# A change to a kernel

A Trainium2 kernel in raw Bass for eight cores. Each change is traced through the code before it is run; then its result is given, and at the end why.

## The inputs

From the reference program:

~~~python
kernel_name = 'mk_xattn_seq_d2_seqx_r8_3f70e7'
~~~

The reference program's inputs, by name, type and shape, before any split over the cores:

~~~text
x: float32 [32, 64, 256]
ctx_1024: float32 [32, 64, 128]
pos_1xS: int32 [1, 64]
mask_BxS_ik0: int32 [32, 64]
L0_xattn_W_mem: float32 [256, 128]
L0_xattn_W_gate: float32 [256, 512]
L0_xattn_b_gate: float32 [256]
L0_xattn_norm_w: float32 [256]
L1_xattn_ln_in_w: float32 [256]
L1_xattn_ln_post_attn_w: float32 [256]
L1_xattn_ln_post_cross_w: float32 [256]
L1_xattn_v_qkv: float32 [256, 768]
L1_xattn_l_qkv: float32 [256, 768]
L1_xattn_v_dense: float32 [256, 256]
L1_xattn_l_dense: float32 [256, 256]
L1_xattn_cq_w: float32 [256, 128]
L1_xattn_ckv_w: float32 [128, 256]
L1_xattn_cdense_w: float32 [128, 256]
L1_xattn_v_gate: float32 [256, 688]
L1_xattn_v_up: float32 [256, 688]
L1_xattn_v_down: float32 [688, 256]
L1_xattn_l_gate: float32 [256, 688]
L1_xattn_l_up: float32 [256, 688]
L1_xattn_l_down: float32 [688, 256]
~~~

## The kernel

This version passes the check below. Parts that the changes do not touch are left out, as marked.

~~~python
from contextlib import ExitStack
import concourse.bass as bass
from concourse import mybir
F32 = mybir.dt.float32
F32R = mybir.dt.float32r
I32 = mybir.dt.int32
ALU = mybir.AluOpType
ACT = mybir.ActivationFunctionType
AX_X = mybir.AxisListType.X
P = 128
B, S, D, C = 32, 64, 256, 128
CORES = 8
TOK = B * S // CORES
NT = TOK // P
KD = D // P
E = 2
HEADS = 16
HD, CHD = D // HEADS, C // HEADS
PAIRS = HEADS // 2
INNER = 688
# ... lines 21 to 26 stand in the diff
MASKED = -1e30
VB, CVB = 2 * HD + 2, 2 * CHD + 2
GU = 2 * INNER
QKV = 3 * D
STAGE = 8 * P
RING = 5
EPS_COL = D
AT_LN = P + S + 8
AT_TRIG = AT_LN + 3 * KD
# ... lines 36 to 38 left out
def build_program(nc, a, out):
    with ExitStack() as ctx:
        def sb(name, shape, dt=F32):
            return ctx.enter_context(nc.sbuf_tensor(name, shape, dt))
        def sem(name):
            return ctx.enter_context(nc.semaphore(name))
        def sems(name, n):
            return [sem(f"{name}{k}") for k in range(n)]
        qkv_hi, qkv_lo = sb("qkv_hi", [P, KD, E, QKV], F32R), sb("qkv_lo", [P, KD, E, QKV], F32R)
        gu_hi, gu_lo = sb("gu_hi", [P, KD * E * GU], F32R), sb("gu_lo", [P, KD * E * GU], F32R)
        down_hi, down_lo = sb("down_hi", [P, UNITS, E * D], F32R), sb("down_lo", [P, UNITS, E * D], F32R)
        stage = sb("stage", [P, RING, STAGE])
        w_late = sb("w_late", [P, 2 * C + KD * C + 2 * D])
        fixed = sb("fixed", [P, FIXED])
        dense_hi, dense_lo = sb("dense_hi", [P, KD, E * D], F32R), sb("dense_lo", [P, KD, E * D], F32R)
        with (nc.sbuf_tensor("xw", [P, KD * C + KD * TOK + TOK], F32) as xw,
              nc.sbuf_tensor("w_gate_x", [P, KD * D], F32) as w_gate_x,
              nc.sbuf_tensor("w_l0", [P, 2 * C + KD * D + 2 * D], F32) as w_l0,
              nc.sbuf_tensor("q0", [P, TOK], F32) as q0,
              nc.sbuf_tensor("p0", [P, 2, P], F32) as p0,
              nc.sbuf_tensor("am", [P, TOK], F32) as am,
              nc.sbuf_tensor("b_hi", [1, D], F32R) as b_hi,
              nc.sbuf_tensor("b_lo", [1, D], F32R) as b_lo,
              nc.sbuf_tensor("norm0", [P, D], F32) as norm0):
            pass
        h = sb("h", [P, NT, INNER])
        h_hi, h_lo = sb("h_hi", [P, UNITS, TOK], F32R), sb("h_lo", [P, UNITS, TOK], F32R)
        t_hi, t_lo = sb("t_hi", [P, KD, E, TOK], F32R), sb("t_lo", [P, KD, E, TOK], F32R)
        f = sb("f", [P, NT, D + 1])
        res = sb("res", [P, NT, D + 1])
        sm = sb("sm", [P, NT, 2, 512])
        v_tok = sb("v_tok", [P, NT, D])
        q_t = sb("q_t", [P, NT, 2, P])
        kblk = sb("kblk", [P, NT, 2, 2, P])
        vblk = sb("vblk", [P, NT, 2, PAIRS, VB])
        ckblk = sb("ckblk", [P, 4, TOK])
        cvblk = sb("cvblk", [P, NT, 2, PAIRS, CVB])
        ctx_n = sb("ctx_n", [P, NT, D])
        ctx_hi, ctx_lo = sb("ctx_hi", [P, NT, KD, P], F32R), sb("ctx_lo", [P, NT, KD, P], F32R)
        mi_hi, mi_lo = sb("mi_hi", [P, NT, D], F32R), sb("mi_lo", [P, NT, D], F32R)
        x2_t = sb("x2_t", [P, NT, KD, P])
        cq_t = sb("cq_t", [P, NT, P])
        cctx_n = sb("cctx_n", [P, NT, C])
        cctx_t = sb("cctx_t", [P, NT, P])
        y = sb("y", [P, NT, D])
        diag = sb("diag", [P, NT, E, P], F32R)
        ident, causal, consts = fixed[:, 0:P], fixed[:, P:P + S], fixed[:, P + S:P + S + 8]
# ... lines 86 to 88 left out
        mask_in = fixed[:, AT_MASK:AT_MASK + 2 * NT].bitcast(I32).rearrange("p (n t) -> p n t", n=2)
# ... lines 90 to 93 left out
        mask_is1, pick, pick_half = sb("mask_is1", [P, 2, NT]), sb("pick", [P, E, NT]), sb("pick_half", [P, E, NT])
        pos_f, pos_neg = sb("pos_f", [S, S]), sb("pos_neg", [S, S])
        onehot = sb("onehot", [S, 2, S])
        trig, trig_s = sb("trig", [P, 2, HD]), sb("trig_s", [P, NT, 2, HD])
        top0, sum0 = sb("top0", [P, NT]), sb("sum0", [P, 2, NT])
        top = sb("top", [P, NT, 2, 8], F32R)
        inv = sb("inv", [P, NT, PAIRS, 2])
        mean_sq, rms = sb("mean_sq", [P, 4, NT]), sb("rms", [P, 4, NT])
        both, minus_half = sb("both", [P, NT]), sb("minus_half", [P, 1])
        idle = sb("idle", [P, 2 * P], F32R)
        ps = ctx.enter_context(nc.psum_tensor("ps", [P, 8, 512], F32))
# ... lines 105 to 109 left out
        w_ctx = w_l0[:, at_ctx:]
# ... lines 111 to 113 left out
        def SC(t, c):
            return 4 * t + c
        def G(t):
            return 4 * t + 2
        def H(t):
            return 4 * t + 3
        def strip_bank(t, j):
            return (SC(t, 0), SC(t, 1), G(t), H(t))[j]
        def half_banks(t, c):
            return ps[:, strip_bank(t, 2 * c):strip_bank(t, 2 * c) + 2, 0:2 * P]
        def part_bank(t, j):
            return (SC(t, 0), SC(t, 1), G(t))[j]
        def turned_bank(t, j):
            return (H(t), SC(t, 0), SC(t, 1))[j]
        GM, TRIG, XT, Q0 = SC(0, 1), SC(0, 1), SC(1, 1), H(1)
# ... lines 129 to 136 stand in the diff
            width = 2 * PARTS[j]
            at = KD * E * 2 * WIDE * j + (k * E + e) * width
            return w[:, at:at + width]
        chunks = [(a["w_qkv"][k, e], P, QKV, qkv_hi[:, k, e], qkv_lo[:, k, e]) for k in range(KD) for e in range(E)]
        DENSE_CHUNK = len(chunks)
        chunks += [(a["w_dense"], P, KD * E * D, dense_hi[:, :, :].rearrange("p k n -> p (k n)"),
                    dense_lo[:, :, :].rearrange("p k n -> p (k n)"))]
        GU_CHUNK = len(chunks)
        for j, width in enumerate(PARTS):
          for k in range(KD):
            at = KD * E * 2 * WIDE * j + k * E * 2 * width
            cols = slice(at, at + E * 2 * width)
            chunks.append((a["w_gu"][:, cols], P, cols.stop - cols.start, gu_hi[:, cols], gu_lo[:, cols]))
        DOWN_CHUNK = len(chunks)
        dh, dl = (w[:, 0:FULL].rearrange("p n c -> p (n c)") for w in (down_hi, down_lo))
# ... lines 152 to 158 stand in the diff
            return h[:, t, j * WIDE:j * WIDE + PARTS[j]]
        def part_count(t, j):
            return t * len(PARTS) + j + 1
# ... lines 162 to 171 stand in the diff
            sem(n) for n in "xw_in fixed_in gate_m_in c_tok_in gate_x_in b_in norm_in late_in".split())
        stored = sem("stored")
        raw_in, w_hi_r, w_lo_r = (sems(n, RING) for n in "raw_in w_hi_r w_lo_r".split())
        zeroed, filled, scale_r, cq_w_r = sem("zeroed"), sem("filled"), sem("scale_r"), sem("cq_w_r")
        pos_done, trig_mm, trig_r, gm_mm, gm_r = (sem(n) for n in "pos_done trig_mm trig_r gm_mm gm_r".split())
        mask_set, is1, pick_v, picks, half_r, diag_r = (
            sem(n) for n in "mask_set is1 pick_v picks half_r diag_r".split())
        ck_mm, ck_r, cv_r = sem("ck_mm"), sem("ck_r"), sem("cv_r")
# ... lines 180 to 187 stand in the diff
        trigs_r, rope_parts, q_rope, k_rope, qt_mm, kt_mm, qt_r, kb_r = (
            sem(n) for n in "trigs_r rope_parts q_rope k_rope qt_mm kt_mm qt_r kb_r".split())
        s_mm, top_r, low_r, exp_r, pt_mm, pt_r = (sems(n, 2) for n in "s_mm top_r low_r exp_r pt_mm pt_r".split())
        pv_mm, inv_r, ctx_r = sems("pv_mm", 2), sems("inv_r", 2), sems("ctx_r", 2)
        ctxt_mm, ctx_hi_r, ctx_lo_r, dense_mm, x2_v, x2_r = (
            sem(n) for n in "ctxt_mm ctx_hi_r ctx_lo_r dense_mm x2_v x2_r".split())
        x2t_mm, x2t_r, cq_mm, cq_r = sem("x2t_mm"), sem("x2t_r"), sem("cq_mm"), sem("cq_r")
        cctxt_mm, cctxt_r, cd_mm, x3_r = sem("cctxt_mm"), sem("cctxt_r"), sem("cd_mm"), sem("x3_r")
        mi_r, mi_hi_r, mi_lo_r, mit_hi_mm, mit_lo_mm, mit_hi_r, mit_lo_r = (
            sem(n) for n in "mi_r mi_hi_r mi_lo_r mit_hi_mm mit_lo_mm mit_hi_r mit_lo_r".split())
        gu_mm, ht_mm, th_r, tg_r, h_r, h_hi_r, h_lo_r, down_mm, y_v, y_r = (
            sem(n) for n in "gu_mm ht_mm th_r tg_r h_r h_hi_r h_lo_r down_mm y_v y_r".split())
# ... lines 200 to 203 left out
        def _(sp):
            def load_chunk(n):
                src, rows, cols = chunks[n][:3]
                if n >= RING:
                    sp.wait_ge(w_lo_r[n % RING], turn(n - RING))
                sp.dma_start(stage[0:rows, n % RING, 0:cols], src).then_inc(raw_in[n % RING], 16)
# ... lines 210 to 214 left out
            sp.dma_start(b_row[:, :], a["b_gate"]).then_inc(b_in, 16)
# ... lines 216 to 221 left out
            for n in range(4, len(chunks)):
                load_chunk(n)
            for t in range(NT):
                sp.wait_ge(y_r, t + 1)
                sp.dma_start(out[t], y[:, t, :]).then_inc(stored, 16)
            sp.wait_ge(stored, 16 * NT)
        @block.scalar
        def _(act):
            def copy(out_, in_, scale=1.0):
                return act.activation(out_, in_, ACT.Copy, scale=scale)
            def split_chunk(n):
                _, rows, cols, hi, _ = chunks[n]
                act.wait_ge(raw_in[n % RING], 16 * turn(n))
                copy(hi, stage[0:rows, n % RING, 0:cols]).then_inc(w_hi_r[n % RING], 1)
# ... lines 236 to 238 left out
            def mean_square(n, t, x, width):
                act.activation(squares(n, t)[:, 0:width], x[:, t, 0:width],
                               ACT.Square, scale=float(D) ** -0.5,
                               accum_out=mean_sq[:, n, t:t + 1]).then_inc(sq_r[n], 1)
            def ck_blocks():
                act.wait_ge(ck_mm, 1)
                for m in range(4):
                    last = copy(ckblk[:, m, :], ps[:, CK, 0:TOK], consts[:, 2 + m:3 + m])
                last.then_inc(ck_r, 1)
            def q0_out(t):
                act.wait_ge(q0_mm, 1)
                copy(q0[:, tile(t)], ps[:, Q0, tile(t)], float(D) ** -0.5).then_inc(q0_r, 1)
            def bias_high():
                act.wait_ge(b_in, 16)
                copy(b_hi[:, :], b_row[:, :]).then_inc(b_hi_r, 1)
# ... lines 254 to 257 left out
            def gm_out():
                act.wait_ge(gm_mm, 1)
                copy(w_ctx[:, D:2 * D], ps[:, GM, 0:D]).then_inc(gm_r, 1)
            def p0_t_out(t):
                act.wait_ge(p0t_mm, t + 1)
                r = slice(64 * t, 64 * t + 64)
                copy(p0[r, 1, :], ps[r, SC(t, 0), 0:P]).then_inc(p0t_r, 1)
            def am_out(t):
                act.wait_ge(am_mm, t + 1)
                copy(am[:, tile(t)], ps[:, H(t), 0:P]).then_inc(am_r, 1)
            def trig_out():
                act.wait_ge(trig_mm, 1)
                copy(trig[:, :, :], ps[:, TRIG, 0:2 * HD]).then_inc(trig_r, 1)
            def mask_tables():
# ... lines 272 to 274 left out
                copy(causal_r[:, :], causal).then_inc(mask_set, 1)
            def diagonals(t):
                act.wait_ge(picks, 1)
                for e in range(E):
                    last = copy(diag[:, t, e, :], ident, pick[:, e, t:t + 1])
                last.then_inc(diag_r, 1)
            def gate(t):
                act.wait_ge(mcz_mm, t + 1)
                act.activation(f[:, t, 0:D], ps[:, G(t), D:2 * D], ACT.Tanh, scale=0.5).then_inc(tanh_r, 1)
            def squares_f(t):
                act.wait_ge(fused, t + 1)
                mean_square(0, t, f, D + 1)
            def squares_g(t):
                act.wait_ge(g_r, t + 1)
                mean_square(1, t, res, D)
            def split_ft(t):
                act.wait_ge(ft_mm, t + 1)
                act.wait_ge(scale_r, 1)
                for k in range(KD):
                    copy(t_hi[:, k, :, tile(t)], ps[:, H(t), k * E * P:(k + 1) * E * P].rearrange("p (e n) -> p e n", e=E),
                         qkv_scale[:, k:k + 1]).then_inc(ft_hi, 1)
            def trig_scale(t):
                act.wait_ge(rms_r[1], t + 1)
                if t == 0:
                    act.wait_ge(trig_r, 1)
                copy(trig_s[:, t], trig[:, :, :], rms[:, 1, t:t + 1]).then_inc(trigs_r, 1)
            def residual(t):
                act.wait_ge(rms_r[0], t + 1)
                copy(res[:, t, 0:D], res[:, t, 0:D], rms[:, 0, t:t + 1]).then_inc(x1_r, 1)
            def values_out(t):
                act.wait_ge(v_mm, t + 1)
                act.wait_ge(rms_r[1], t + 1)
                copy(v_tok[:, t, :], ps[:, H(t), 0:D], rms[:, 1, t:t + 1]).then_inc(v_r, 1)
            def fill_vblk(t):
                act.wait_ge(v_r, t + 1)
                v = v_tok[:, t, :].rearrange("p (h e c) -> p h e c", h=PAIRS, e=2)
                for b in range(2):
                    for e in range(2):
                        last = copy(vblk[64 * e:64 * e + 64, t, b, :, e * HD:(e + 1) * HD], v[64 * b:64 * b + 64, :, e, :])
                last.then_inc(vb_r, 1)
            def q_out(t):
                act.wait_ge(qt_mm, t + 1)
                copy(q_t[:, t, :, :], ps[:, G(t), 0:2 * P]).then_inc(qt_r, 1)
# ... lines 318 to 323 left out
            def probs_t_out(t, k, c):
                act.wait_ge(pt_mm[k], 2 * t + c + 1)
                copy(sm[:, t, c, :], ps[:, SC(t, c), :]).then_inc(pt_r[k], 1)
            def ctx_t_out(t):
                act.wait_ge(ctxt_mm, t + 1)
                copy(ctx_hi[:, t], ps[:, G(t), 0:D].rearrange("p (k n) -> p k n", k=KD)).then_inc(ctx_hi_r, 1)
            def squares_x2(t):
                act.wait_ge(x2_r, t + 1)
                mean_square(2, t, res, D + 1)
            def x2_t_out(t):
                act.wait_ge(x2t_mm, t + 1)
                copy(x2_t[:, t], ps[:, G(t), 0:D]).then_inc(x2t_r, 1)
            def cq_out(t):
                act.wait_ge(cq_mm, t + 1)
                copy(cq_t[:, t, :], ps[:, G(t), 2 * P:3 * P], float(CHD) ** -0.5).then_inc(cq_r, 1)
            def cctx_t_out(t):
                act.wait_ge(cctxt_mm, t + 1)
                copy(cctx_t[:, t, :], ps[:, G(t), 3 * P:4 * P]).then_inc(cctxt_r, 1)
            def squares_x3(t):
                act.wait_ge(x3_r, t + 1)
                mean_square(3, t, res, D + 1)
            def mi_high(t):
                act.wait_ge(mi_r, t + 1)
                act.wait_ge(rms_r[3], t + 1)
                copy(mi_hi[:, t, :], f[:, t, 0:D], rms[:, 3, t:t + 1]).then_inc(mi_hi_r, 1)
            def mi_high_out(t):
                act.wait_ge(mit_hi_mm, t + 1)
                copy(t_hi[:, :, :, tile(t)], ps[:, G(t), :].rearrange("p (k e n) -> p k e n", k=KD, e=E)
                     ).then_inc(mit_hi_r, 1)
            def tanh_part(t, j):
                act.wait_ge(gu_mm, part_count(t, j))
# ... lines 355 to 363 stand in the diff
            bias_high()
            exp0(0)
            exp0(1)
            diagonals(0)
            diagonals(1)
            gm_out()
            p0_t_out(0)
            p0_t_out(1)
            am_out(0)
# ... lines 373 to 452 left out
        def _(dve):
            def split_hi(n):
                _, rows, cols, hi, _ = chunks[n]
                dve.wait_ge(raw_in[n % RING], 16 * turn(n))
                dve.tensor_copy(hi, stage[0:rows, n % RING, 0:cols]).then_inc(w_hi_r[n % RING], 1)
            def split_lo(n):
                _, rows, cols, hi, lo = chunks[n]
                dve.wait_ge(w_hi_r[n % RING], turn(n))
                dve.tensor_tensor(lo, stage[0:rows, n % RING, 0:cols], f32(hi), ALU.subtract).then_inc(w_lo_r[n % RING], 1)
            def lo_part(out_, full, hi_part):
                return dve.tensor_tensor(out_, full, f32(hi_part), ALU.subtract)
            def weighted_sum(out_, in0, factor, in1):
                return dve.scalar_tensor_tensor(out=out_, in0=in0, scalar=factor, in1=in1, op0=ALU.mult, op1=ALU.add)
            def idle_zeros():
                dve.memset(f32(idle[:, :]), 0.0).then_inc(idle_set, 1)
            def fixed_columns():
                for x in (f, res):
# ... lines 470 to 477 left out
            def less_top0(t):
                src, p, highest = ps[:, SC(t, 0), 0:S], p0[:, 0, t * S:(t + 1) * S], top0[:, t:t + 1]
# ... lines 480 to 501 left out
            def picks_half():
                dve.wait_ge(picks, 1)
                dve.tensor_scalar(pick_half[:, :, :], pick[:, :, :], 0.5, None, ALU.mult).then_inc(half_r, 1)
            def bias_low():
                dve.wait_ge(b_hi_r, 1)
                lo_part(b_lo[:, :], b_row[:, :], b_hi[:, :]).then_inc(b_lo_r, 1)
# ... lines 508 to 510 left out
                dve.wait_ge(pos_done, 1)
                dve.tensor_scalar(pos_neg[:, :], pos_f[:, :], 0.0, float(S), ALU.is_lt, ALU.mult).then_inc(pos_done, 1)
                dve.wait_ge(pos_done, 2)
                dve.tensor_tensor(pos_f[:, :], pos_f[:, :], pos_neg[:, :], ALU.add).then_inc(pos_done, 1)
                dve.wait_ge(pos_done, 3)
                dve.tensor_scalar(pos_f[:, :], pos_f[:, :], 0.0, float(S - 1), ALU.max, ALU.min).then_inc(pos_done, 1)
                dve.wait_ge(pos_done, 4)
                dve.tensor_scalar(onehot[:, :, :], pos_f[:, :].unsqueeze(1).to_broadcast([S, 2, S]),
                                  consts[0:S, 7:8], None, ALU.is_equal).then_inc(pos_done, 1)
# ... lines 520 to 526 stand in the diff
                weighted_sum(x, x, 0.5, ps[:, XT, t * D:(t + 1) * D]).then_inc(fused, 1)
            def weigh(t):
                dve.wait_ge(fused, t + 1)
                dve.wait_ge(norm_in, 16)
                dve.tensor_tensor(res[:, t, 0:D], f[:, t, 0:D], norm0[:, :], ALU.mult).then_inc(g_r, 1)
            def split_ft(t):
                dve.wait_ge(ft_hi, KD * (t + 1))
                for k in range(KD):
                    dve.scalar_tensor_tensor(
                        out=t_lo[:, k, :, tile(t)], in0=ps[:, H(t), k * E * P:(k + 1) * E * P].rearrange("p (e n) -> p e n", e=E),
                        scalar=qkv_scale[:, k:k + 1], in1=f32(t_hi[:, k, :, tile(t)]), op0=ALU.mult, op1=ALU.subtract
                    ).then_inc(ft_lo, 1)
            def rotary(t, part):
                dve.wait_ge(trigs_r, t + 1)
                dve.wait_ge(qk_mm, t + 1)
                cols = slice(part * D, (part + 1) * D)
                ra, rb, qk = sm[:, t, 0, cols], ps[:, SC(t, part), 0:D], ps[:, G(t), cols]
# ... lines 544 to 553 left out
            def k_out(t):
                dve.wait_ge(kt_mm, t + 1)
                k = ps[:, H(t), D:2 * D].rearrange("p (m n) -> p m n", m=2)
# ... lines 557 to 562 left out
            def context(t, k):
                width, block_, to = ((HD, VB, ctx_n), (CHD, CVB, cctx_n))[k]
                dve.wait_ge(pv_mm[k], t + 1)
                pv = ps[:, H(t), 0:PAIRS * block_].rearrange("p (h c) -> p h c", c=block_)
                dve.reciprocal(inv[:, t, :, :], pv[:, :, 2 * width:block_]).then_inc(inv_r[k], 1)
                dve.wait_ge(inv_r[k], t + 1)
                to = to[:, t, :].rearrange("p (h e c) -> p h e c", h=PAIRS, e=2)
                for e in range(2):
                    last = dve.tensor_tensor(to[:, :, e, :], pv[:, :, e * width:(e + 1) * width],
                                             inv[:, t, :, e:e + 1].to_broadcast([P, PAIRS, width]), ALU.mult)
                last.then_inc(ctx_r[k], 1)
            def cv_blocks():
                dve.wait_ge(ck_mm, 1)
                cv = ps[:, CV, 0:TOK].rearrange("p (t h e c) -> p t h e c", t=NT, h=PAIRS, e=2)
# ... lines 577 to 581 left out
            def ctx_t_low(t):
                dve.wait_ge(ctx_hi_r, t + 1)
                lo_part(ctx_lo[:, t], ps[:, G(t), 0:D].rearrange("p (k n) -> p k n", k=KD), ctx_hi[:, t]).then_inc(ctx_lo_r, 1)
            def add_dense(t):
# ... lines 586 to 588 left out
                weighted_sum(res[:, t, 0:D], ps[:, H(t), 0:D], pick[:, 0, t:t + 1], res[:, t, 0:D]).then_inc(x2_v, 1)
                dve.wait_ge(x2_v, t + 1)
                weighted_sum(res[:, t, 0:D], ps[:, H(t), D:2 * D], pick[:, 1, t:t + 1], res[:, t, 0:D]).then_inc(x2_r, 1)
            def x3_weigh(t):
                dve.wait_ge(x3_r, t + 1)
                dve.wait_ge(late_in, 16)
                dve.tensor_tensor(f[:, t, 0:D], res[:, t, 0:D], ln_mlp, ALU.mult).then_inc(mi_r, 1)
            def add_cross(t):
                dve.wait_ge(cd_mm, t + 1)
                dve.tensor_tensor(res[:, t, 0:D], ps[:, H(t), 0:D], res[:, t, 0:D], ALU.add).then_inc(x3_r, 1)
# ... lines 599 to 602 left out
            def mi_low_out(t):
                dve.wait_ge(mit_lo_mm, t + 1)
                dve.tensor_copy(t_lo[:, :, :, tile(t)], ps[:, H(t), :].rearrange("p (k e n) -> p k e n", k=KD, e=E)
                                ).then_inc(mit_lo_r, 1)
            def mlp(t, j):
                x, width, bank = h_part(t, j), PARTS[j], ps[:, part_bank(t, j), :]
                dve.wait_ge(th_r, part_count(t, j))
                dve.scalar_tensor_tensor(out=x, in0=x, scalar=1.0, in1=bank[:, 0:width],
                                         op0=ALU.add, op1=ALU.mult).then_inc(tg_r, 1)
                dve.wait_ge(tg_r, part_count(t, j))
# ... lines 613 to 630 stand in the diff
            ones_in_blocks()
            less_top0(0)
            mask_bits()
            pick_first()
            less_top0(1)
            shares0(0)
            pick_second()
            shares0(1)
# ... lines 639 to 697 left out
        def _(pool):
            def split_lo(n):
                _, rows, cols, hi, lo = chunks[n]
                pool.wait_ge(w_hi_r[n % RING], turn(n))
                pool.tensor_tensor(lo, stage[0:rows, n % RING, 0:cols], f32(hi), ALU.subtract).then_inc(w_lo_r[n % RING], 1)
# ... lines 703 to 752 left out
        def _(pe):
            def mm(o, lhs, rhs, start=True, stop=True):
                return pe.matmul(o, lhs, rhs, start=start, stop=stop, skip_group_check=True)
            def product(o, lh, ll, rh, rl, start=False, stop=False):
                mm(o, lh, rh, start, False)
                mm(o, lh, rl, False, False)
                return mm(o, ll, rh, False, stop)
            def keep_warm(n, bank):
                for _ in range(n):
                    mm(ps[:, bank, 0:2 * P], idle[:, 0:P], idle[:, :])
            def idle_product(bank):
                mm(ps[:, bank, 0:2 * P], idle[:, 0:P], idle[:, :])
# ... lines 765 to 772 stand in the diff
            def warm_half(t, k):
                pe.wait_ge(exp_r[k], 2 * t + 1)
                idle_product(SC(t, 1))
            def warm_probs(t, k):
                pe.wait_ge(exp_r[k], 2 * t + 2)
                idle_product(G(t))
            def warm_dense(t):
                pe.wait_ge(ctx_lo_r, t + 1)
                idle_product(G(t))
            def warm_cross(t):
                pe.wait_ge(x2_r, t + 1)
                idle_product(H(t))
            def warm_norm():
                pe.wait_ge(pt_r[1], 1)
                idle_product(SC(0, 0))
            def gate_bias(t):
                pe.wait_ge(zeroed, 2)
                pe.wait_ge(b_lo_r, 1)
                for part in (b_hi, b_lo):
                    mm(ps[:, G(t), D:2 * D], ones_row[:, :], part[:, :], False, False)
            def q0_product():
                pe.wait_ge(xw_in, 16)
                for k in range(KD):
                    last = mm(ps[:, Q0, 0:TOK], w_mem[:, k * C:(k + 1) * C], x_t[:, k, :], k == 0, k == KD - 1)
                last.then_inc(q0_mm, 1)
            def gm_product():
                pe.wait_ge(gate_m_in, 16)
                for k in range(KD):
                    last = mm(ps[:, GM, 0:D], w_mem[:, k * C:(k + 1) * C], w_gate_m[:, k * D:(k + 1) * D], k == 0, k == KD - 1)
                last.then_inc(gm_mm, 1)
            def trig_product():
                pe.wait_ge(pos_done, 5)
                pe.wait_ge(gm_r, 1)
                mm(ps[:, TRIG, 0:2 * HD], onehot[:, :, :], trig_tab).then_inc(trig_mm, 1)
            def gate_x(t, k):
                pe.wait_ge(gate_x_in, 16)
                z = ps[:, G(t), D:2 * D]
                mm(z, x_t[:, k, tile(t)], w_gate_x[:, k * D:(k + 1) * D], k == 0, False)
            def x_tokens():
                pe.wait_ge(xw_in, 16)
                pe.wait_ge(fixed_in, 16)
                for t in range(NT):
                    for k in range(KD):
                        at = (t * KD + k) * P
                        last = pe.transpose(ps[:, XT, at:at + P], x_t[:, k, tile(t)], ident)
                last.then_inc(xt_mm, 1)
            def scores0(t):
                pe.wait_ge(q0_r, t + 1)
                for b in range(2):
                    c = slice(t * P + b * S, t * P + (b + 1) * S)
                    last = mm(ps[64 * b:64 * b + 64, SC(t, 0), 0:S], q0[:, c], c_t[:, c])
                last.then_inc(sc0_mm, 1)
            def probs0_t(t):
                pe.wait_ge(p0_r, t + 1)
                pe.wait_ge(fixed_in, 16)
                r = slice(64 * t, 64 * t + 64)
                p = p0[:, 0, t * S:(t + 1) * S]
                if t == 0:
                    last = pe.transpose(ps[r, SC(t, 0), 0:P], p, ident)
                else:
                    last = mm(ps[r, SC(t, 0), 0:P], p, ident)
                last.then_inc(p0t_mm, 1)
            def attend0(t):
                pe.wait_ge(p0t_r, t + 1)
                pe.wait_ge(c_tok_in, 16)
                if t == NT - 1:
                    pe.wait_ge(q0_r, NT)
                r = slice(64 * t, 64 * t + 64)
                for b in range(2):
                    last = mm(ps[:, H(t), b * S:(b + 1) * S], c_tok[r, b, :], p0[r, 1, b * S:(b + 1) * S])
                last.then_inc(am_mm, 1)
            def context_gate(t):
# ... lines 845 to 851 stand in the diff
                mm(ps[:, CK, 0:TOK], w_ckv[:, 0:C], c_t)
                for t in range(NT):
                    last = mm(ps[:, CV, t * P:(t + 1) * P], c_t[:, tile(t)], w_ckv[:, C:2 * C])
                last.then_inc(ck_mm, 1)
            def fused_t(t):
                pe.wait_ge(fused, t + 1)
                pe.wait_ge(diag_r, t + 1)
                for k in range(KD):
                    last = mm(ps[:, H(t), k * E * P:(k + 1) * E * P], f[:, t, k * P:(k + 1) * P], f32(diag[:, t]))
                last.then_inc(ft_mm, 1)
            def qkv_high(t, k):
                pe.wait_ge(ft_hi, KD * t + k + 1)
                for e in range(E):
                    pe.wait_ge(w_lo_r[(k * E + e) % RING], turn(k * E + e))
                    mm(ps[:, G(t), :], t_hi[:, k, e, tile(t)], qkv_hi[:, k, e, 0:2 * D], k + e == 0, False)
                    mm(ps[:, G(t), :], t_hi[:, k, e, tile(t)], qkv_lo[:, k, e, 0:2 * D], False, False)
            def qkv_low(t):
                for k in range(KD):
                    pe.wait_ge(ft_lo, KD * t + k + 1)
                    for e in range(E):
                        last = mm(ps[:, G(t), :], t_lo[:, k, e, tile(t)], qkv_hi[:, k, e, 0:2 * D], False, k + e == KD + E - 2)
                last.then_inc(qk_mm, 1)
            def qkv_values(t):
                pe.wait_ge(ft_lo, KD * (t + 1))
                w = slice(2 * D, 3 * D)
                for k in range(KD):
                    for e in range(E):
                        pe.wait_ge(w_lo_r[(k * E + e) % RING], turn(k * E + e))
                        last = product(ps[:, H(t), 0:D], t_hi[:, k, e, tile(t)], t_lo[:, k, e, tile(t)], qkv_hi[:, k, e, w],
                                       qkv_lo[:, k, e, w], k + e == 0, k + e == KD + E - 2)
                last.then_inc(v_mm, 1)
            def mask(t, idle_products=0):
                if t == 0:
                    pe.wait_ge(mask_set, 1)
                    pe.wait_ge(am_r, 1)
                keep_warm(idle_products, SC(t, 0))
# ... lines 888 to 890 left out
            def causal_rows(t, c):
                for j in range(2 * c, 2 * c + 2):
                    mm(ps[:, strip_bank(t, j), 0:2 * P], ident_r[:, :],
                       causal_r[:, :].unsqueeze(1).to_broadcast([P, 4, S]), True, False)
            def keys_t(t, idle_products=0):
                pe.wait_ge(v_r, t + 1)
                keep_warm(idle_products, H(t))
                pe.wait_ge(k_rope, t + 1)
                for i in range(2, 4):
                    last = pe.transpose(ps[:, H(t), i * P:(i + 1) * P], sm[:, t, 0, i * P:(i + 1) * P], ident)
                last.then_inc(kt_mm, 1)
            def queries_t(t):
                pe.wait_ge(q_rope, t + 1)
                for i in range(2):
                    last = pe.transpose(ps[:, G(t), i * P:(i + 1) * P], sm[:, t, 0, i * P:(i + 1) * P], ident)
                last.then_inc(qt_mm, 1)
            def scores(t):
# ... lines 908 to 910 left out
                for m in range(2):
                    for j in range(4):
                        for b in range(2):
                            r, s = slice(32 * j, 32 * j + 32), slice(b * S, (b + 1) * S)
                            last = mm(ps[64 * b:64 * b + 64, strip_bank(t, j), m * P:(m + 1) * P], q_t[r, t, m, s],
# ... lines 916 to 918 left out
            def cross_scores(t):
# ... lines 920 to 922 left out
                for j in range(4):
                    for b in range(2):
                        r, s = slice(32 * j, 32 * j + 32), slice(b * S, (b + 1) * S)
                        last = mm(ps[64 * b:64 * b + 64, strip_bank(t, j), 0:2 * P], cq_t[r, t, s],
# ... lines 927 to 935 left out
            def probs_t(t, k, c):
                pe.wait_ge(exp_r[k], 2 * t + c + 1)
                for i in range(4):
                    last = pe.transpose(ps[:, SC(t, c), i * P:(i + 1) * P], sm[:, t, c, i * P:(i + 1) * P], ident)
                last.then_inc(pt_mm[k], 1)
            def values(t, k, c):
# ... lines 942 to 947 left out
                blocks, width = ((vblk, VB), (cvblk, CVB))[k]
                for h in range(PAIRS):
                    j, m = (h % 4, h // 4) if k == 0 else (h // 2, h % 2)
                    if j // 2 != c:
                        continue
                    at = j % 2 * 2 * P + m * P
                    for b in range(2):
                        last = mm(ps[64 * b:64 * b + 64, H(t), h * width:(h + 1) * width],
                                  sm[:, t, c, at + b * S:at + (b + 1) * S], blocks[:, t, b, h, :])
                if c == 1:
                    last.then_inc(pv_mm[k], 1)
            def context_t(t):
                pe.wait_ge(ctx_r[0], t + 1)
                for k in range(KD):
                    last = pe.transpose(ps[:, G(t), k * P:(k + 1) * P], ctx_n[:, t, k * P:(k + 1) * P], ident)
                last.then_inc(ctxt_mm, 1)
            def dense(t):
                pe.wait_ge(w_lo_r[DENSE_CHUNK % RING], turn(DENSE_CHUNK))
                pe.wait_ge(ctx_hi_r, t + 1)
                for k in range(KD):
                    mm(ps[:, H(t), :], ctx_hi[:, t, k, :], dense_hi[:, k, :], k == 0, False)
                    mm(ps[:, H(t), :], ctx_hi[:, t, k, :], dense_lo[:, k, :], False, False)
                pe.wait_ge(ctx_lo_r, t + 1)
                for k in range(KD):
                    last = mm(ps[:, H(t), :], ctx_lo[:, t, k, :], dense_hi[:, k, :], False, k == KD - 1)
                last.then_inc(dense_mm, 1)
            def cross_input_t(t):
                pe.wait_ge(x2_r, t + 1)
                for k in range(KD):
                    last = pe.transpose(ps[:, G(t), k * P:(k + 1) * P], res[:, t, k * P:(k + 1) * P], ident)
                last.then_inc(x2t_mm, 1)
            def cross_q(t):
                pe.wait_ge(x2t_r, t + 1)
                pe.wait_ge(cq_w_r, 1)
                for k in range(KD):
                    last = mm(ps[:, G(t), 2 * P:3 * P], w_cq[:, k * C:(k + 1) * C], x2_t[:, t, k, :], k == 0, k == KD - 1)
                last.then_inc(cq_mm, 1)
            def cross_context_t(t):
                pe.wait_ge(ctx_r[1], t + 1)
                pe.transpose(ps[:, G(t), 3 * P:4 * P], cctx_n[:, t, :], ident).then_inc(cctxt_mm, 1)
            def cross_dense(t):
                pe.wait_ge(cctxt_r, t + 1)
                mm(ps[:, H(t), 0:D], cctx_t[:, t, :], w_cdense).then_inc(cd_mm, 1)
            def mlp_input_t(t):
                pe.wait_ge(mi_hi_r, t + 1)
                for k in range(KD):
                    last = mm(ps[:, G(t), k * E * P:(k + 1) * E * P], mi_hi[:, t, k * P:(k + 1) * P], diag[:, t])
# ... lines 995 to 997 left out
                for k in range(KD):
                    last = mm(ps[:, H(t), k * E * P:(k + 1) * E * P], mi_lo[:, t, k * P:(k + 1) * P], diag[:, t])
                last.then_inc(mit_lo_mm, 1)
            def gate_up(t, j):
                pe.wait_ge(mit_hi_r, t + 1)
                o = ps[:, part_bank(t, j), 0:2 * PARTS[j]]
                for k in range(KD):
                    n = GU_CHUNK + KD * j + k
                    pe.wait_ge(w_lo_r[n % RING], turn(n))
                    for e in range(E):
                        mm(o, t_hi[:, k, e, tile(t)], gu_part(gu_hi, j, k, e), k + e == 0, False)
                        mm(o, t_hi[:, k, e, tile(t)], gu_part(gu_lo, j, k, e), False, False)
                pe.wait_ge(mit_lo_r, t + 1)
                for k in range(KD):
                    for e in range(E):
                        last = mm(o, t_lo[:, k, e, tile(t)], gu_part(gu_hi, j, k, e), False, k + e == KD + E - 2)
                last.then_inc(gu_mm, 1)
# ... lines 1015 to 1036 stand in the diff
            x_tokens()
            warm_start()
            warm_start()
            warm_start()
            warm_start()
            warm_start()
            warm_start()
            warm_start()
            warm_start()
# ... lines 1046 to 1053 left out
            gate_x(0, 1)
            gm_product()
            probs0_t(0)
            probs0_t(1)
            gate_bias(0)
            attend0(0)
            attend0(1)
            gate_x(1, 0)
            context_gate(0)
# ... lines 1063 to 1068 stand in the diff
            warm_gate()
            warm_gate()
            warm_gate()
            warm_gate()
            warm_gate()
            warm_gate()
            fused_t(0)
            fused_t(1)
            qkv_high(0, 0)
# ... lines 1078 to 1234 left out
def kernel(**inputs):
    import numpy as np
    import concourse.bacc as bacc
    from concourse.bass_utils import run_bass_kernel_spmd as run
    v = {n: np.ascontiguousarray(x) for n, x in inputs.items()}
    def by_k(w):
        return w.reshape(-1, P, w.shape[1]).transpose(1, 0, 2).reshape(P, -1)
    x, cx = v["x"].reshape(CORES, TOK, D), v["ctx_1024"].reshape(CORES, TOK, C)
    x_t = x.transpose(0, 2, 1).reshape(CORES, KD, P, TOK).transpose(0, 2, 1, 3).reshape(CORES, P, KD * TOK)
    w_mem = np.broadcast_to(by_k(v["L0_xattn_W_mem"]), (CORES, P, KD * C))
    ctx_tok = cx.reshape(CORES, NT, 2, S, C).transpose(0, 1, 3, 2, 4).reshape(CORES, P, 2 * C)
    types = v["mask_BxS_ik0"].reshape(-1)
    split = {
        "xw": np.concatenate([w_mem, x_t, cx.transpose(0, 2, 1)], axis=2),
# ... lines 1249 to 1252 left out
    w_gate_m = np.concatenate([by_k(wg[D:]), v["L0_xattn_W_mem"].T], axis=1)
    w_qkv = np.concatenate([v[f"L1_xattn_{e}_qkv"] for e in experts], axis=1).reshape(KD, P, E, QKV).transpose(0, 2, 1, 3)
    w_dense = by_k(np.concatenate([v[f"L1_xattn_{e}_dense"] for e in experts], axis=1))
    w_late = np.concatenate([v["L1_xattn_ckv_w"], by_k(v["L1_xattn_cq_w"]), v["L1_xattn_cdense_w"],
                             np.broadcast_to(v["L1_xattn_ln_post_attn_w"], (P, D))], axis=1)
    w_gu = np.zeros((P, KD * E * GU), np.float32)
    for e, name in enumerate(experts):
        for u, kind in enumerate(("gate", "up")):
            w = v[f"L1_xattn_{name}_{kind}"].reshape(KD, P, INNER)
            for k in range(KD):
                for j, width in enumerate(PARTS):
                    at = KD * E * 2 * WIDE * j + ((k * E + e) * 2 + u) * width
                    w_gu[:, at:at + width] = w[k, :, j * WIDE:j * WIDE + width]
    downs = np.concatenate([v[f"L1_xattn_{e}_down"] for e in experts], axis=1)
    ln = np.stack([v[n].reshape(KD, P).T for n in ("L1_xattn_ln_in_w", "L1_xattn_ln_post_cross_w",
                                                   "L0_xattn_norm_w")], axis=1)
    p = np.arange(P)
    fixed = np.zeros((P, FIXED), np.float32)
    fixed[:, 0:P] = np.eye(P)
    fixed[:, P:P + S] = np.where(np.arange(S)[None, :] <= (p % S)[:, None], 0.0, MASKED)
# ... lines 1273 to 1276 left out
    fixed[:, P + S + 6] = p % S != S - 1
    fixed[:, P + S + 7] = p
    inv_freq = (1.0 / np.float32(10000.0) ** (np.arange(0, HD, 2, dtype=np.float32) / np.float32(HD))).astype(np.float32)
    angle = np.outer(np.arange(S, dtype=np.float32), inv_freq).astype(np.float32)
    cos, sin = np.cos(angle), np.sin(angle)
    fixed[:, AT_LN:AT_LN + 3 * KD] = ln.reshape(P, 3 * KD)
    fixed[0:S, AT_TRIG:AT_TRIG + 2 * HD] = np.concatenate([cos, cos, -sin, sin], axis=1)
    fixed[:, AT_POS:AT_POS + S] = v["pos_1xS"].reshape(1, S).astype(np.int32).view(np.float32)
    mask = np.stack([types, np.roll(types, -1)]).reshape(2, CORES, NT, P).transpose(1, 3, 0, 2)
# ... lines 1286 to 1294 stand in the diff
    nc = bacc.Bacc("TRN2", target_bir_lowering=False, num_devices=1)
    a = {n: nc.dram_tensor(f"in_{n}", x.shape, mybir.dt.from_np(x.dtype), kind="ExternalInput").ap()
         for n, x in {**shared, **per_core[0]}.items()}
    out = nc.dram_tensor("out_y", (NT, P, D), F32, kind="ExternalOutput").ap()
    build_program(nc, a, out)
    r = run(nc, [{f"in_{n}": x for n, x in {**shared, **mine}.items()} for mine in per_core],
            core_ids=list(range(CORES)))
    return np.concatenate([r.results[c]["out_y"] for c in range(CORES)], axis=0).reshape(B, S, D)
~~~

## The check

Each version is built for the chip and then run in the instruction-level simulator with its race detector on. The run must end, and the outputs must be finite and agree with the reference within bounds. A version can fail by a data race, a semaphore race, a deadlock, NaN or inf, wrong values, a read of memory that it has not written, or a refusal by the build. The simulator fills memory that was never written with NaN and refuses most reads of bytes that still belong to an earlier tile.

## Change 1, to the kernel above

~~~diff
--- before.py
+++ after.py
@@ -21,6 +21,7 @@
 FULL = INNER // P
 LEFT = INNER - FULL * P
 UNITS = FULL + 1
+HALF = P // 2
 WIDE = 2 * P
 PARTS = tuple(min(WIDE, INNER - at) for at in range(0, INNER, WIDE))
 EPS = 1e-6
@@ -129,8 +130,6 @@
         CK, CV = SC(0, 0), SC(0, 1)
         def tile(t):
             return slice(t * P, (t + 1) * P)
-        def inner(n):
-            return slice(0, P if n < FULL else LEFT)
         def blocks_of(j):
             return range(2 * j, 2 * j + (2 if j < len(PARTS) - 1 else UNITS - 2 * j))
         def gu_part(w, j, k, e):
@@ -152,7 +151,7 @@
         for n in range(0, FULL, 2):
             cols = slice(n * E * D, min(n + 2, FULL) * E * D)
             chunks.append((a["w_down"][:, cols], P, cols.stop - cols.start, dh[:, cols], dl[:, cols]))
-        chunks.append((a["w_down_left"], LEFT, E * D, down_hi[0:LEFT, FULL], down_lo[0:LEFT, FULL]))
+        chunks.append((a["w_down_left"], P, E * D, down_hi[:, FULL], down_lo[:, FULL]))
         def turn(n):
             return n // RING + 1
         def h_part(t, j):
@@ -162,10 +161,7 @@
         def turned_parts(t, j):
             bank = ps[:, turned_bank(t, j), 0:2 * P].rearrange("p (n c) -> p n c", c=P)
             n = 2 * j
-            if j < len(PARTS) - 1:
-                return [(h_hi[:, n:n + 2, tile(t)], h_lo[:, n:n + 2, tile(t)], bank)]
-            return [(h_hi[:, n, tile(t)], h_lo[:, n, tile(t)], bank[:, 0]),
-                    (h_hi[0:LEFT, n + 1, tile(t)], h_lo[0:LEFT, n + 1, tile(t)], bank[0:LEFT, 1])]
+            return h_hi[:, n:n + 2, tile(t)], h_lo[:, n:n + 2, tile(t)], bank
         def down_chunk(n):
             return DOWN_CHUNK + (n // 2 if n < FULL else (FULL + 1) // 2)
         xw_in, fixed_in, gate_m_in, c_tok_in, gate_x_in, b_in, norm_in, late_in = (
@@ -180,8 +176,8 @@
         idle_set, b_hi_r, b_lo_r = sem("idle_set"), sem("b_hi_r"), sem("b_lo_r")
         q0_mm, q0_r, sc0_mm, top0_r, low0_r, exp0_r, sum0_r, inv0_r, p0_r = (
             sem(n) for n in "q0_mm q0_r sc0_mm top0_r low0_r exp0_r sum0_r inv0_r p0_r".split())
-        p0t_mm, p0t_r, am_mm, am_r, mcz_mm, tanh_r, gated, fused, g_r, xt_mm = (
-            sem(n) for n in "p0t_mm p0t_r am_mm am_r mcz_mm tanh_r gated fused g_r xt_mm".split())
+        p0t_mm, p0t_r, am_mm, am_r, mcz_mm, mem_mm, tanh_r, gated, fused, g_r, xt_mm = (
+            sem(n) for n in "p0t_mm p0t_r am_mm am_r mcz_mm mem_mm tanh_r gated fused g_r xt_mm".split())
         sq_r, vsum_r, rms_r, x1_r = sems("sq_r", 4), sem("vsum_r"), sems("rms_r", 4), sem("x1_r")
         ft_mm, ft_hi, ft_lo, qk_mm, v_mm, v_r, vb_r = (
             sem(n) for n in "ft_mm ft_hi ft_lo qk_mm v_mm v_r vb_r".split())
@@ -355,9 +351,8 @@
                 act.activation(h_part(t, j), ps[:, part_bank(t, j), 0:PARTS[j]], ACT.Tanh, scale=0.5).then_inc(th_r, 1)
             def split_h(t, j):
                 act.wait_ge(ht_mm, part_count(t, j))
-                for hi, _, turned in turned_parts(t, j):
-                    last = copy(hi, turned)
-                last.then_inc(h_hi_r, 1)
+                hi, _, turned = turned_parts(t, j)
+                copy(hi, turned).then_inc(h_hi_r, 1)
             act.preload_act_table(ACT.Exp)
             q0_out(0)
             q0_out(1)
@@ -520,7 +515,8 @@
             def fuse(t):
                 x = f[:, t, 0:D]
                 dve.wait_ge(tanh_r, t + 1)
-                dve.scalar_tensor_tensor(out=x, in0=x, scalar=1.0, in1=ps[:, G(t), 0:D],
+                dve.wait_ge(mem_mm, t + 1)
+                dve.scalar_tensor_tensor(out=x, in0=x, scalar=1.0, in1=ps[:, SC(t, 0), 0:D],
                                          op0=ALU.add, op1=ALU.mult).then_inc(gated, 1)
                 dve.wait_ge(gated, t + 1)
                 dve.wait_ge(xt_mm, 1)
@@ -613,18 +609,19 @@
                 dve.tensor_tensor(x, x, bank[:, width:2 * width], ALU.mult).then_inc(h_r, 1)
             def h_low(t, j):
                 dve.wait_ge(h_hi_r, part_count(t, j))
-                for hi, lo, turned in turned_parts(t, j):
-                    last = lo_part(lo, turned, hi)
-                last.then_inc(h_lo_r, 1)
+                hi, lo, turned = turned_parts(t, j)
+                lo_part(lo, turned, hi).then_inc(h_lo_r, 1)
             def result(t):
+                first, second = ps[:, H(t), 0:D], ps[:, G(t), 0:D]
                 dve.wait_ge(half_r, 1)
                 dve.wait_ge(down_mm, t + 1)
-                weighted_sum(res[:, t, 0:D], ps[:, H(t), 0:D], pick_half[:, 0, t:t + 1], res[:, t, 0:D]).then_inc(y_v, 1)
-                dve.wait_ge(y_v, t + 1)
-                second = ps[:, H(t), D:2 * D]
-                if t == NT - 1:
-                    second = ps[:, G(t), 0:D]
+                weighted_sum(res[:, t, 0:D], first, pick_half[:, 0, t:t + 1], res[:, t, 0:D]).then_inc(y_v, 1)
+                if t == 0:
+                    dve.wait_ge(y_v, 1)
+                    weighted_sum(res[:, t, 0:D], ps[:, H(t), D:2 * D], pick_half[:, 1, t:t + 1], res[:, t, 0:D]).then_inc(y_v, 1)
+                else:
                     dve.wait_ge(down_mm, t + 2)
+                dve.wait_ge(y_v, t + 2)
                 weighted_sum(y[:, t, :], second, pick_half[:, 1, t:t + 1], res[:, t, 0:D]).then_inc(y_r, 1)
             idle_zeros()
             fixed_columns()
@@ -765,8 +762,8 @@
             def warm_start():
                 idle_product(H(0))
             def warm_gate():
-                pe.wait_ge(p0t_r, 1)
-                idle_product(SC(0, 0))
+                pe.wait_ge(trig_r, 1)
+                idle_product(TRIG)
             def warm_keys(t):
                 pe.wait_ge(v_r, t + 1)
                 idle_product(H(t))
@@ -845,7 +842,11 @@
                 pe.wait_ge(gm_r, 1)
                 pe.wait_ge(am_r, t + 1)
                 pe.wait_ge(gate_m_in, 16)
-                mm(ps[:, G(t), :], am[:, tile(t)], w_ctx, False, True).then_inc(mcz_mm, 1)
+                mm(ps[:, G(t), D:2 * D], am[:, tile(t)], w_ctx[:, D:2 * D], False, True).then_inc(mcz_mm, 1)
+            def context_memory(t):
+                pe.wait_ge(gm_r, 1)
+                pe.wait_ge(am_r, t + 1)
+                mm(ps[:, SC(t, 0), 0:D], am[:, tile(t)], w_ctx[:, 0:D]).then_inc(mem_mm, 1)
             def ctx_kv():
                 pe.wait_ge(late_in, 16)
                 pe.wait_ge(pv_mm[0], 1)
@@ -1015,22 +1016,43 @@
             def turn_h(t, j):
                 pe.wait_ge(h_r, part_count(t, j))
                 for n in blocks_of(j):
-                    r = inner(n)
-                    width, at = r.stop, (n - 2 * j) * P
-                    last = pe.transpose(ps[0:width, turned_bank(t, j), at:at + P], h[:, t, n * P:n * P + width], ident)
+                    at = (n - 2 * j) * P
+                    if n < FULL:
+                        last = pe.transpose(ps[:, turned_bank(t, j), at:at + P], h[:, t, n * P:n * P + P], ident)
+                        continue
+                    for r in (slice(0, HALF), slice(HALF, P)):
+                        last = mm(ps[r, turned_bank(t, j), at:at + P], h[:, t, INNER - HALF:INNER], ident)
                 last.then_inc(ht_mm, 1)
             def down(t):
-                parts = [(H(t), slice(0, E * D))] if t < NT - 1 else [(H(t), slice(0, D)), (G(t), slice(D, E * D))]
-                for bank, cols in parts:
-                    for n in range(UNITS):
+                def units(bank, cols, which, first, last_unit):
+                    for n in which:
                         if t == 0:
                             pe.wait_ge(w_lo_r[down_chunk(n) % RING], turn(down_chunk(n)))
                         if bank == H(t) and n % 2 == 0:
                             pe.wait_ge(h_lo_r, part_count(t, n // 2))
-                        r = inner(n)
-                        last = product(ps[:, bank, 0:cols.stop - cols.start], h_hi[r, n, tile(t)], h_lo[r, n, tile(t)],
-                                       down_hi[r, n, cols], down_lo[r, n, cols], n == 0, n == UNITS - 1)
-                    last.then_inc(down_mm, 1)
+                        last = product(ps[:, bank, 0:cols.stop - cols.start], h_hi[:, n, tile(t)], h_lo[:, n, tile(t)],
+                                       down_hi[:, n, cols], down_lo[:, n, cols], n == first, n == last_unit)
+                    return last
+                def left_units():
+                    if t == 0:
+                        pe.wait_ge(w_lo_r[down_chunk(FULL) % RING], turn(down_chunk(FULL)))
+                        pe.wait_ge(h_lo_r, part_count(t, FULL // 2))
+                    terms = [(h_hi, down_hi), (h_hi, down_lo), (h_lo, down_hi)]
+                    ends = []
+                    for i, (lhs, rhs) in enumerate(terms):
+                        for e, bank in enumerate((H(t), G(t))):
+                            r = slice(HALF * e, HALF * e + HALF)
+                            ends.append(mm(ps[:, bank, 0:D], lhs[r, FULL, tile(t)], rhs[r, FULL, e * D:(e + 1) * D],
+                                           e == 1 and i == 0, t == 1 - e and i == len(terms) - 1))
+                    return ends[-2]
+                if t == 0:
+                    units(H(t), slice(0, E * D), range(FULL - 1), 0, None)
+                    left_units()
+                    units(H(t), slice(0, E * D), range(FULL - 1, FULL), 0, FULL - 1).then_inc(down_mm, 1)
+                else:
+                    units(H(t), slice(0, D), range(FULL), 0, None)
+                    left_units().then_inc(down_mm, 1)
+                    units(G(t), slice(D, E * D), range(FULL), None, FULL - 1).then_inc(down_mm, 1)
             pe.wait_ge(idle_set, 1)
             keep_warm(12, H(0))
             q0_product()
@@ -1063,6 +1085,8 @@
             gate_x(1, 1)
             gate_bias(1)
             context_gate(1)
+            context_memory(0)
+            context_memory(1)
             trig_product()
             warm_gate()
             warm_gate()
@@ -1286,9 +1310,12 @@
     tables = np.broadcast_to(fixed, (CORES, P, FIXED)).copy()
     tables[:, :, AT_MASK:AT_MASK + 2 * NT] = np.ascontiguousarray(mask.astype(np.int32)).view(np.float32).reshape(CORES, P, 2 * NT)
     split["fixed"] = tables
+    w_left = np.zeros((P, E * D), np.float32)
+    for at in (HALF - LEFT, P - LEFT):
+        w_left[at:at + LEFT] = downs[FULL * P:]
     shared = {
         "w_gate_x": by_k(wg[:D]), "w_gate_m": w_gate_m, "norm": np.broadcast_to(v["L0_xattn_norm_w"], (P, D)), "w_late": w_late, "w_dense": w_dense, "w_qkv": w_qkv, "w_gu": w_gu, "w_down": by_k(downs[:FULL * P]),
-        "w_down_left": downs[FULL * P:], "b_gate": v["L0_xattn_b_gate"].reshape(1, D),
+        "w_down_left": w_left, "b_gate": v["L0_xattn_b_gate"].reshape(1, D),
     }
     shared = {n: np.ascontiguousarray(x) for n, x in shared.items()}
     per_core = [{n: np.ascontiguousarray(x[c]) for n, x in split.items()} for c in range(CORES)]
~~~

### Trace

1. Hunks, in order.
- Constants: `HALF = 64`. With INNER = 688: FULL = 5, LEFT = 48, UNITS = 6, PARTS = (256, 256, 176).
- `inner` removed.
- The last down chunk becomes P rows into `down_hi[:, 5]` and `down_lo[:, 5]`.
- `turned_parts` returns one triple over 128 rows.
- New semaphore `mem_mm`.
- `split_h` and `h_low` use one instruction each.
- `fuse` reads `ps[:, SC(t, 0), 0:D]` after `mem_mm`.
- `result` has three sums at t = 0 and two at t = 1, on banks H(t) and G(t), with `y_v` and `down_mm`.
- `warm_gate` moves to bank TRIG behind `trig_r`.
- `context_gate` is narrowed to columns D:2D; `context_memory` is new.
- `turn_h` makes two 64-row copies of the last columns of `h`.
- `down` is restructured with row halves.
- The call order gains two `context_memory` calls.
- The host builds `w_left` [128, 512].

2. Left-over weights. `for at in (HALF - LEFT, P - LEFT)` gives at = 16 and 80, so rows 16:64 and 80:128 both hold downs[640:688]; rows 0:16 and 64:80 are zero. The chunk list is 4 qkv + 1 dense + 6 gate/up = 11, then 11, 12, 13 for down, and 14 for the left-over. `down_chunk(5)` = 11 + 3 = 14, ring slot 4, turn 3. The stage slot has 1024 columns and 512 are used. `split_chunk` and `split_lo` take `rows` from the tuple, so all 128 rows of `down_hi[:, 5]` are written. Closed.

3. Transposed left-over. At j = 2, `blocks_of` gives 4 and 5. n = 4 transposes columns 512:640 to columns 0:128 of bank SC(t, 1). n = 5 issues `mm(ps[r, ...], h[:, t, INNER - HALF:INNER], ident)` for rows 0:64 and 64:128. The stationary operand is [128, 64] at columns 624:688 and the moving one is [128, 128], so the output is [64, 128]. Row i holds column 624 + i, thus rows 16:64 hold 640:688, matching step 2. Are columns 624:640 written? They lie in `h_part(t, 2)`, 512:688, and `h_r` at 3(t+1) covers it. The values are finite, so the zero rows of `w_left` give zero.

4. Does either start flag spoil the n = 4 block? As the Trainium skill's PSUM page states, a start clears bits, not data, over the bank and the written quadrants; nothing accumulates here. Both copies together fill all 128 rows, so `split_h` reads [128, 2, 128] with every byte written. The output at partitions 64:128 is a legal column position. The reads by ScalarE and then VectorE stay ordered by `ht_mm` and `h_hi_r`. Closed.

5. `h_hi` and `h_lo` reuse the bytes of the layer-0 buffers released by the `with` block. Unit 5 of `h_hi` is words 2656:2912 of that area, over the end of `w_l0` and the start of `q0`; unit 5 of `h_lo` is 4192:4448, over `norm0`. Could a read of those be open? `context_memory` reads `w_ctx` and `am` on PE. Its completion precedes `mem_mm`, `fuse`, `g_r` and the entire layer; `norm0` is read by `weigh` on the DVE, followed by `g_r`. The writers wait behind `ht_mm`. Closed by that chain.

6. `down(0)`. The first `units` call runs n = 0..3 into H(0) = 3, columns 0:512, start at n = 0 only. Waits on `h_lo_r` are 1 and 2. `left_units` waits for chunk 14 and `h_lo_r` 3. It then issues, for i = 0..2, e = 0: rows 0:64 into bank 3 columns 0:256, start False; e = 1: rows 64:128 into bank 2 columns 0:256, start True at i = 0, stop at i = 2. Then n = 4 into bank 3 with start False and stop True, followed by the increment. Bank 3 holds both experts' units 0..4 plus expert 0's left-over; bank 2 holds expert 1's left-over. The hi·hi, hi·lo and lo·hi terms are all present.

7. Is bank 2 free then? It was `part_bank(0, 2)`. `h_lo_r` ≥ 3 follows `turn_h(0, 2)`, which waits for `h_r` = 3, after the tanh and both `mlp` reads. Is there a row-tile collision? The skill's error concerns different row tiles of one mode in one bank and quadrant; tile 0 writes only H(t) and tile 64 only G(t). Full-array matmuls beside them are a different mode. Contracted operands start at the same partition, 0 or 64, on both sides. Closed.

8. `down(1)`. `units(H(1), 0:D, range(5), 0, None)` starts at n = 0 and waits `h_lo_r` 4, 5, 6. `left_units` adds to bank 7 with stop at i = 2 for e = 0, since `t == 1 - e`; bank 6 starts at e = 1, i = 0. `ends[-2]` is the i = 2, e = 0 matmul, the last write to bank 7, and takes `down_mm` to 2. Then expert 1's units 0..4 go into bank 6, never with start, so they add to the left-over; the last gives `down_mm` = 3. Weights were already awaited at t = 0.

9. `result(0)`: `down_mm` ≥ 1, sum from bank 3 columns 0:D, `y_v` = 1; wait; bank 3 columns D:2D, `y_v` = 2; wait for 2; the last sum uses bank 2. Is bank 2 complete at `down_mm` = 1? Its matmuls precede the incrementing one, and the TensorE page states that matmuls end in program order. `result(1)`: `down_mm` ≥ 2, bank 7, `y_v` = 3; waits for 3 and 3; bank 6. While VectorE reads bank 7, PE writes bank 6 only. In-place updates of `res` each have a wait. Closed.

10. Layer 0. `context_memory(t)` starts bank SC(t, 0), 0 or 4. Earlier users: scores and `probs0_t`, read last by `p0_t_out(t)`. `am_r` ≥ t+1 follows `attend0(t)`, which waits `p0t_r` ≥ t+1. So the reads are finished. The operand `w_ctx[:, 0:D]` came with `gate_m_in`, already awaited on PE; `am` is covered by `am_r`. The result is the same product as before.

11. Who overwrites SC(t, 0) before `fuse(t)`? The old `warm_gate` targeted bank 0 and would have; it now targets TRIG = SC(0, 1) = 1. `trig_product` also writes bank 1. After that PE meets `fused_t(0)` and `fused_t(1)`, which wait for `fused` 1 and 2, each after the `gated` read. Every later PE write is behind those. `squares_f(t)` waits for `fused` as well. Closed for the printed lines.

12. Bank 1 under `warm_gate`: GM was copied before `trig_product` by `gm_r`, and the trig values are copied before `trig_r`. No other reader of bank 1 is pending at that point.

13. Deadlock? `warm_gate` now needs `trig_out` on ScalarE before `fused_t`. `trig_product` is ahead of it on PE and its inputs need neither `fused_t` nor `ft_mm`. It would block only if ScalarE placed `trig_out` behind `split_ft`; ScalarE's order after `am_out(0)` is left out. Likewise `fuse(0)` now needs `am_out(1)`, through `context_gate(1)`; `attend0(1)` precedes `context_gate(0)`, so its input is ready early. Neither cycle is shown by a printed line.

14. `context_gate` narrowed: bits of D:2D were set by `gate_x` with start and start is False, so it still accumulates; nothing printed reads G(t) 0:D before `qkv_high` restarts the bank.

15. Weighing: no fault was found. The riskiest new access is VectorE's read of SC(t, 0) in `fuse`, closed by `warm_gate` moving to TRIG and by `pe.wait_ge(fused, t + 1)` in `fused_t`. The remaining doubt is the unseen ScalarE order around `trig_out`. The forecast is a pass.

Verdict before the run: it passes the check (chance of passing: 84 in 100).

### Result

The version passed the check.

## Why change 1 passed

A near version failed with a data race:

~~~text
PsumBankConflict: PSUM bank conflict (core 0): DVE READ(ps) and the earlier PE WRITE(ps) both use PSUM bank 0, partitions 0-31, and nothing orders them: the earlier instruction is PE instruction #64 and engine DVE is only synchronized with PE instructions through #54.
Prior Instruction I-705 :  PE Matmult wait:S[p0t_r]>=1 out=[dt.float32@ps_set:[[4096, 128], [1, 256]]] in=[dt.float32r@idle_set:[[256, 128], [1, 256]], dt.float32r@idle_set:[[256, 128], [1, 128]]] start_tensor_calc=True stop_tensor_calc=True tile_size=(128, 128) tile_position=(0, 0) 
[cut]
~~~

From that version to this one:

~~~diff
--- before.py
+++ after.py
@@ -763,6 +763,6 @@
                 idle_product(H(0))
             def warm_gate():
-                pe.wait_ge(p0t_r, 1)
-                idle_product(SC(0, 0))
+                pe.wait_ge(trig_r, 1)
+                idle_product(TRIG)
             def warm_keys(t):
                 pe.wait_ge(v_r, t + 1)
~~~

The change moves the product read by `fuse` out of the gate's bank and into `SC(t, 0)`. `fuse(0)` now reads bank 0 with `in1=ps[:, SC(t, 0), 0:D]` after `dve.wait_ge(mem_mm, t + 1)`. The easiest break is a later PE write to bank 0. After `context_memory(1)` and `trig_product()`, PE issues eight `warm_gate()` calls before `fused_t(0)`, the first later call to wait on `fused`.

In the near version those calls wait only for `p0t_r` ≥ 1, already met at `attend0(0)`, and write `idle_product(SC(0, 0))`. The message names such a matmul: `wait:S[p0t_r]>=1`, 256 columns, idle operands, bank 0. It says nothing orders it with a DVE read. The reader's operands are not printed, but it is likely the first instruction of `fuse(0)`.

The passing version has `idle_product(TRIG)`, which is bank 1, behind `pe.wait_ge(trig_r, 1)`. By then `gm_out` and `trig_out` have read that bank, and bank 0 stays untouched until `pe.wait_ge(fused, t + 1)`. The rule comes from the message and from the PSUM page: two engines on one bank and quadrant need an order.

The new left-over halves hold too. Partitions 0:64 accumulate only into `H(t)` and 64:128 only into `G(t)`. `ends[-2]` is the last write to bank 7, and each bank gets one start.

The trace in hindsight. The forecast was right. Step 11 decided it: it found that the old `warm_gate` would write bank 0 between `context_memory` and `fuse`, which is the near version's conflict, and step 12 cleared the new bank. Recounted: at = 16 and 80, chunk 14 in slot 4 at turn 3, words 2656:2912 and 4192:4448 (assuming no padding), `down_mm` 1, 2, 3 and `y_v` 1, 2, 3. Step 10 rests on left-out lines for the load behind `gate_m_in` and for `at_ctx`. Step 13 left ScalarE's order around `trig_out` open; the pass settles that doubt for the simulator, since no deadlock occurred. The row-tile argument of step 7 on a chip is not run.

To carry over. When a result moves to another PSUM bank, list every filler matmul that the PE queue issues between the new write and its reader, and check that each targets a different bank or quadrant, or waits for that read, or touches other columns and is covered by the reader's own wait. A filler's old wait may already be met before the new read and then does not order the filler after that read.
